# A change to a kernel

A Trainium2 kernel in raw Bass. Each change is traced through the code before it is run; then its result is given, and at the end why.

## The inputs

From the reference program:

~~~python
kernel_name = 'mk_conv_attn_hybrid_d4_conv_nchw512_r4_86b449'
~~~

The reference program's inputs, by name, type and shape:

~~~text
x: float32 [16, 128, 32, 32]
L0_conv_conv_w: float32 [128, 8, 3, 3]
L0_conv_bn1_gamma: float32 [128]
L0_conv_bn1_beta: float32 [128]
L0_conv_bn2_gamma: float32 [128]
L0_conv_bn2_beta: float32 [128]
L0_conv_prelu_a: float32 [128]
L1_conv_w_qkv: float32 [384, 128]
L1_conv_w_dw: float32 [384, 1, 5, 5]
L1_conv_w_pw: float32 [48, 8, 8]
L1_conv_w_proj: float32 [128, 256]
L1_conv_bn_gamma: float32 [128]
L1_conv_bn_beta: float32 [128]
L2_attn_wq_s: float32 [128, 128]
L2_attn_wk_s: float32 [128, 128]
L2_attn_wv_r: float32 [128, 32]
L2_attn_wq_r: float32 [128, 128]
L2_attn_wk_ret: float32 [16, 16]
L2_attn_w_out: float32 [128, 128]
L2_ffn_router_w: float32 [11, 128]
L2_ffn_W1: float32 [6, 128, 341]
L2_ffn_b1: float32 [6, 341]
L2_ffn_W2: float32 [6, 341, 128]
L2_ffn_b2: float32 [6, 128]
L3_attn_Wq: float32 [128, 4096]
L3_attn_bq: float32 [4096]
L3_attn_Wk: float32 [128, 1024]
L3_attn_bk: float32 [1024]
L3_attn_Wv: float32 [128, 1024]
L3_attn_bv: float32 [1024]
L3_attn_Wo: float32 [1024, 128]
L3_attn_bo: float32 [128]
L3_ffn_gate_w: float32 [1, 128, 8]
L3_ffn_experts: float32 [8, 128, 128]
~~~

## The kernel

This version passes the check below. Parts that the changes do not touch are left out, as marked.

~~~python
from contextlib import ExitStack
import concourse.bass as bass
from concourse import mybir
F32 = mybir.dt.float32
BF16 = mybir.dt.bfloat16
ALU = mybir.AluOpType
ACT = mybir.ActivationFunctionType
AX = mybir.AxisListType
C = 128
B = 16
HW = 32
N = HW * HW
T = B * N
CH = 512
# ... lines 15 to 33 left out
    def sb(self, name, shape, dt=F32):
        return self.ctx.enter_context(self.nc.sbuf_tensor(f"{self.tag}_{name}", shape, dt))
# ... lines 36 to 52 left out
def phase_constants(nc, K):
    with Mem(nc, "const") as m:
        s = m.sem("step")
        with nc.Block() as block:
            @block.gpsimd
            def _(g):
                step = Chain(g, s)
                step(g.memset(K["ident"][:, :], 1.0))
                step(g.memset(K["ones"][:, :], 1.0))
# ... lines 62 to 69 left out
def rsqrt_eps(g, step, K, out, var, eps):
    n = out.shape[-1]
    step(g.tensor_scalar(out, var, float(eps), None, ALU.add))
    step(g.tensor_tensor(out, out, K["neghalf"][:, 0:n], ALU.pow))
def phase_conv(nc, K, D, X):
    P = HW + 2
# ... lines 76 to 78 left out
    with Mem(nc, "conv") as m:
# ... lines 80 to 90 left out
        img = [m.sb(f"img{u}", [C, P, P], BF16) for u in range(2)]
# ... lines 92 to 117 left out
        with nc.Block() as block:
# ... lines 119 to 169 left out
            def _(v):
# ... lines 171 to 196 left out
                step(v.tensor_scalar(RDEV, RDEV, M1, None, ALU.subtract))
# ... lines 198 to 207 left out
                step(v.tensor_scalar(BB1, C0, M1, S1, ALU.subtract, ALU.mult))
                step(v.tensor_scalar(BB1, BB1, B1v, None, ALU.add))
# ... lines 210 to 216 left out
                step(v.tensor_scalar(wrow[:, :], wrow[:, :], WM, None, ALU.subtract))
                step(v.reduce_sum(WM, wrow[:, :], AX.X))
                step(v.tensor_scalar(WM, WM, 1.0 / NW, None, ALU.mult))
                step(v.tensor_scalar(wtmp[:, :], wrow[:, :], WM, None, ALU.subtract))
# ... lines 221 to 224 left out
                step(v.tensor_reduce(SW, wrow[:, :], AX.X, ALU.add, apply_absolute_value=True))
# ... lines 226 to 243 left out
                step(v.tensor_scalar(ONEMA, PA, -1.0, 1.0, ALU.mult, ALU.add))
                step(v.tensor_scalar(T2, C0, T2C, None, ALU.add))
                v.sem_inc(coef2_ready, 1)
                with v.Fori(0, B // 2) as i:
                    for u in range(2):
# ... lines 249 to 251 left out
                        v.scalar_tensor_tensor(yb, xb, sm[:, 4, bass.ds(b, 1)], yb, ALU.mult, ALU.add)\
# ... lines 253 to 257 left out
                        v.scalar_tensor_tensor(xb, negpart[u][:, :], ONEMA, xb, ALU.mult, ALU.add)\
# ... lines 259 to 306 left out
SIDE = 36
# ... lines 308 to 311 left out
MARGIN = 1
# ... lines 313 to 315 left out
def tap_weights(w_dw):
# ... lines 317 to 321 left out
    for g, (gy, gx) in enumerate(PLACES):
        for t, (py, px) in enumerate(PATTERN):
            y, x = gy + py, gx + px
            if 0 <= y < 5 and 0 <= x < 5 and (y, x) not in seen:
                seen.add((y, x))
# ... lines 327 to 329 left out
def wait_if(eng, sem, value):
    if not isinstance(value, int) or value > 0:
        eng.wait_ge(sem, value)
# ... lines 333 to 340 left out
SLOT = {0: [("tp", "agg", 0)], 1: [("tp", "agg", 1)], 2: [("tp", "agg", 2)], 3: [("tp", "agg", 3)],
        5: [("vk", "agg")], 7: [("den",), ("nb", 0)],
# ... lines 343 to 356 left out
def phase_linatt(nc, K, D, X):
    with Mem(nc, "la") as m:
# ... lines 359 to 403 left out
        def window(u, p, dy, dx, rows=HW):
            at = MARGIN + dy * SIDE + dx
            return pad[u][:, p, at:at + rows * SIDE].rearrange("c (y x) -> c y x", x=SIDE)[:, :, 0:HW]
# ... lines 407 to 423 left out
        with nc.Block() as block:
# ... lines 425 to 460 left out
            def _(pe):
# ... lines 462 to 471 left out
                def group(b, n, i):
# ... lines 473 to 478 left out
                    at = MARGIN + (gy + 16 * h) * SIDE + gx
                    for j in range(4):
                        view = rep[:, p - 1, j, at:at + 16 * SIDE].rearrange("c (y x) -> c y x", x=SIDE)
# ... lines 482 to 491 left out
                def work(step, b, u, last):
# ... lines 493 to 514 left out
                    elif kind == "den":
# ... lines 516 to 558 left out
            def _(v):
# ... lines 560 to 576 left out
                def work(step, b, u, last):
# ... lines 578 to 597 left out
                    elif kind == "den":
                        v.wait_ge(den_ready, b + 1)
                        v.tensor_scalar(rec[:, :], dp[0:64, :], EPS_ATT, None, ALU.add).then_inc(den_read, 1)
# ... lines 601 to 609 left out
                def tap(b, u, t):
# ... lines 611 to 615 left out
                    else:
                        v.wait_ge(tap_done, TAPS * b + t)
                        v.scalar_tensor_tensor(out, image, taps[:, t:t + 1], out, ALU.mult, ALU.add).then_inc(tap_done, 1)
# ... lines 619 to 691 left out
def phase_linatt_norm(nc, K, D, X):
    with Mem(nc, "lan") as m:
# ... lines 694 to 697 left out
        S, T0, V = (cv[:, i:i + 1] for i in range(3))
# ... lines 699 to 704 left out
        with nc.Block() as block:
# ... lines 706 to 716 left out
            def _(g):
# ... lines 718 to 721 left out
                rsqrt_eps(g, step, K, S, mv[:, 1:2], EPS)
                g.sem_inc(s_ready, 1)
            @block.vector
            def _(v):
# ... lines 726 to 730 left out
                step(v.tensor_mul(S, S, par[:, 0:1]))
                step(v.tensor_mul(T0, S, mv[:, 0:1]))
# ... lines 733 to 740 left out
            def _(a):
                a.wait_ge(coef_ready, 1)
                with a.Fori(0, NT // 2) as i:
                    for u in range(2):
                        a.wait_ge(y_in[u], 16 * i + 16)
                        a.activation(y[u][:, :], y[u][:, :], ACT.Identity, bias=T0, scale=S).then_inc(lin_ready, 1)
# ... lines 747 to 756 left out
class LayerNorm:
    def __init__(self, m, K, X, r=2):
        self.K, self.X, self.r = K, X, r
# ... lines 760 to 795 left out
    def gpsimd(self, g, n, u):
# ... lines 797 to 799 left out
        g.tensor_tensor(rstd, self.mv[u][:, :, 1], self.K["eps"][:, :], ALU.add).then_inc(self.gp, 1)
# ... lines 801 to 827 left out
def phase_attn_prep(nc, K, D, X):
    R = 4
    with Mem(nc, "ap") as m:
# ... lines 831 to 837 left out
        left = [[m.sb(f"left{w}{z}", [C, CH]) for z in range(2)] for w in range(R)]
# ... lines 839 to 848 left out
        with nc.Block() as block:
            @block.sync
            def _(sp):
                for dst, src in ((wq, "wq_s"), (wk, "wk_s"), (wqr, "wq_rT"), (wkr, "wk_retT")):
                    sp.dma_start(dst[:, :], D[src]).then_inc(w_in, 16)
# ... lines 854 to 865 left out
            def _(g):
# ... lines 867 to 871 left out
                def lows(n, w):
                    for z in range(2):
                        g.wait_ge(mid, 2 * n + z + 1)
                        g.tensor_tensor(part[w][:, z, 2, :], left[w][z][:, :], part[w][:, z, 1, :], ALU.subtract).then_inc(low, 1)
# ... lines 876 to 889 left out
                    ln.tensor_back(pe, n, u)
                    if ahead(n):
                        ln.tensor_front(pe, n + 2, u)
                    pe.wait_ge(ln.saved, n + 1)
                    for z, w in enumerate((wq, wk)):
                        wait_if(pe, left1, 2 * n - 1 + z)
                        pe.matmul(pz[z][:, :], w[:, :], xc[u][:, :], start=True, stop=True).then_inc(z_ready, 1)
                    for h in range(2):
                        wait_if(pe, uv_saved, 2 * n - 1 + h)
                        for r in range(2):
                            k = 2 * h + r
                            done = pe.matmul(puv[h][:, r, :], xc[u][:, k * C:(k + 1) * C], wuv[:, :], start=True, stop=True)
                        done.then_inc(uv_ready, 1)
                for n in range(2):
                    ln.tensor_front(pe, n, n)
                over(pe, NCH, step)
            @block.vector
            def _(v):
                step = Chain(v, vec)
                v.wait_ge(w_in, 80)
                v.wait_ge(m_ready, 1)
                step(v.tensor_mul(wkr[:, :], wkr[:, :], mask16[:, :]))
                v.sem_inc(w_ready, 1)
                v.wait_ge(wu_mm, 1)
                v.tensor_copy(wuv[:, 0:C], pw[:, :]).then_inc(w_ready, 1)
                def step(n, w, last):
                    u = w % 2
                    wait_if(v, uv_ready, 2 * n - 2)
                    ln.vector_save(v, n, xc[u][:, :])
                    if not isinstance(n, int) or n > 0:
                        results(n - 1, (w - 1) % R)
                    if ahead(n):
                        ln.vector_stats(v, n + 2, u)
                def results(n, w):
                    for z in range(2):
                        v.wait_ge(high, 2 * n + z + 1)
                        wait_if(v, low, 2 * (n - R) + z + 1)
                        v.scalar_tensor_tensor(left[w][z][:, :], pz[z][:, :], SCALE if z == 0 else 1.0,
                                               part[w][:, z, 0, :], ALU.mult, ALU.subtract).then_inc(left1, 1)
                    for h in range(2):
                        v.wait_ge(uv_ready, 2 * n + h + 1)
                        wait_if(v, u_out[w], 16 // R * (n - w))
                        v.tensor_copy(us[w][:, 2 * h:2 * h + 2, :], puv[h][:, :, :]).then_inc(uv_saved, 1)
                for n in range(2):
                    ln.vector_stats(v, n, n)
                over(v, NCH, step, R, 2)
                results(NCH - 1, R - 1)
            @block.scalar
            def _(a):
                def step(n, w, last):
                    if not isinstance(n, int) or n > 0:
                        mids(n - 1, (w - 1) % R)
                    if not last:
                        ln.scalar(a, n + 1, (w + 1) % 2)
                    if ahead(n, 3):
                        ln.sync(a, n + 3, (w + 1) % 2)
                    for z in range(2):
                        a.wait_ge(z_ready, 2 * n + z + 1)
                        wait_if(a, z_out[w], 16 // R * (n - w))
                        a.activation(part[w][:, z, 0, :], pz[z][:, :], ACT.Copy, scale=SCALE if z == 0 else 1.0).then_inc(high, 1)
                def mids(n, w):
                    for z in range(2):
                        a.wait_ge(left1, 2 * n + z + 1)
                        a.copy(part[w][:, z, 1, :], left[w][z][:, :]).then_inc(mid, 1)
                for n in range(2):
                    ln.sync(a, n, n)
                ln.scalar(a, 0, 0)
                ln.sync(a, 2, 0)
                over(a, NCH, step, R)
                mids(NCH - 1, R - 1)
# ... lines 960 to 965 stand in the diff
EXP_AT = (28, 12)
SUM_AT = (30, 14)
ROWS_AT = (17, 1)
def side_work(k, first, last):
    post = not first
    work = []
    if post:
        if k == ROWS_AT[1]:
            work.append(("rows", 1))
        for n in range(4):
            if k == TOKENS_AT[0] + n:
                work.append(("tokens", 1, n))
        for h in range(2):
            if k == BACK_AT[h]:
                work.append(("back", h))
            if k == WOUT_AT[h]:
                work.append(("wout", h))
    for n in range(4):
        if k == TOKENS_AT[1] + n:
            work.append(("tokens", 0, n))
    if not last:
        if k == ROWS_AT[0]:
            work.append(("rows", 0))
        work += [("max", n) for n in range(QUAD * k, QUAD * k + QUAD)]
    return work
TAIL = ([("tokens", 1, n) for n in range(4)] + [("back", 0), ("wout", 0), ("back", 1), ("wout", 1)])
def phase_attn(nc, K, D, X):
    SIDE0 = MAX_UNITS + 2
    SIDE1 = sum(len(side_work(k, True, False)) for k in range(STEPS))
    SIDE2 = sum(len(side_work(k, False, False)) for k in range(STEPS))
    SIDE3 = sum(len(side_work(k, False, True)) for k in range(STEPS))
    assert SIDE2 % 2 == 0
# ... lines 998 to 1004 stand in the diff
        ub = [m.sb(f"ub{h}", [C, 4, C]) for h in range(2)]
        prod = m.sb("prod", [C, 4, 2 * C])
        oc = m.sb("oc", [C, CH])
        wout = m.sb("wout", [C, C])
        sim = m.sb("sim", [C, 32, 2])
        sm1 = m.sb("sm1", [C, 32])
# ... lines 1011 to 1017 stand in the diff
        num = m.ps("num", [C, CH])
        den = m.ps("den", [C, CH])
        w_in, const_ready = m.sem("w_in"), m.sem("const_ready")
        op_in = [[m.sem(f"op_in{u}{z}") for z in range(2)] for u in range(2)]
        row_in = [[m.sem(f"row_in{u}{z}") for z in range(2)] for u in range(2)]
        u_in = [m.sem("u_in0"), m.sem("u_in1")]
        rv_in = [m.sem("rv_in0"), m.sem("rv_in1")]
        side_ready, side_saved = m.sem("side_ready"), m.sem("side_saved")
        s_ready, p_ready, pv_done = m.sem("s_ready"), m.sem("p_ready"), m.sem("pv_done")
        pair_done, den_done = m.sem("pair_done"), m.sem("den_done")
        num_saved, den_saved = m.sem("num_saved"), m.sem("den_saved")
        row_step, row_ready = m.sem("row_step"), m.sem("row_ready")
# ... lines 1030 to 1035 stand in the diff
            return SIDE2 * b + SIDE0 + SIDE1 - SIDE2
        def is_first(b):
            return isinstance(b, int) and b == 0
        def side_at(b, what, last=False):
            n = 0
            for k in range(STEPS):
                for w in side_work(k, is_first(b), last):
                    n += 1
                    if w == what:
                        return side_base(b) + n
            raise ValueError(what)
        TAIL_BASE = SIDE0 + SIDE1 + SIDE2 * (B - 2) + SIDE3
        def back_at(b, h):
            if isinstance(b, int) and b == B:
                return TAIL_BASE + TAIL.index(("back", h)) + 1
            return side_at(b, ("back", h), isinstance(b, int) and b == B - 1)
        def bank_of(b, at):
            return (SIDE0 + at) % 2 if is_first(b) else (SIDE0 + SIDE1 + at) % 2
        def loads(b, u):
            return 96 * (b - u) + 192
        def rows_count(b, u):
            return 24 * (b - u) + 48
        with nc.Block() as block:
            @block.sync
            def _(sp):
                sp.dma_start(wout[:, :], D["w_out"]).then_inc(w_in, 16)
                def load(b, u, z):
                    for side_of, (dst, terms) in enumerate(((qo[u], Q_TERMS), (ko[u], K_TERMS))):
                        for i, t in enumerate(terms):
                            sp.dma_start(dst[DH * i:DH * i + DH, QUAD * z:QUAD * z + QUAD, :],
                                         D["qk"][side_of, t, 64 * z:64 * z + 64, bass.ds(b * N, N)]
                                         .rearrange("(s d) n -> d s n", d=DH)).then_inc(op_in[u][z], 16)
                def rows(b, u, z):
                    sp.wait_ge(row_ready, 2 * b + z + 1)
                    for t in range(3):
                        sp.dma_start(qo[u][KQ + t:KQ + t + 1, QUAD * z:QUAD * z + QUAD, :], mrow[z][:, t, :])\
                          .then_inc(row_in[u][z], 16)
                def values_of(b, u):
                    sp.dma_start(rvt[u][:, :, :], D["u"][:, bass.ds(8 * b, 8), C:C + RVW]).then_inc(rv_in[u], 16)
                def search_of(b, h):
                    sp.dma_start(ub[h][:, :, :], D["u"][:, bass.ds(8 * b + 4 * h, 4), 0:C]).then_inc(u_in[h], 16)
                for z in range(2):
                    load(0, 0, z)
                values_of(0, 0)
                for z in range(2):
                    load(1, 1, z)
                for z in range(2):
                    rows(0, 0, z)
                def slot(b, u, last):
                    if not last and not is_first(b):
                        sp.wait_ge(s_ready, 64 * b)
                        load(b + 1, 1 - u, 1)
                    if not last:
                        wait_if(sp, pv_done, 32 * b)
                        values_of(b + 1, 1 - u)
                    if not is_first(b):
                        rows(b, u, 1)
                        if not isinstance(b, int) or b > 1:
                            sp.wait_ge(side_ready, side_at(b - 1, ("back", 1)))
                        search_of(b - 1, 1)
                        sp.wait_ge(side_ready, side_at(b, ("back", 0), last))
                    if not last:
                        rows(b + 1, 1 - u, 0)
                    search_of(b, 0)
                    if not isinstance(b, int) or b < B - 2:
                        sp.wait_ge(s_ready, 64 * b + 48)
                        load(b + 2, u, 0)
                over(sp, B, slot)
                sp.wait_ge(side_ready, side_at(B - 1, ("back", 1), True))
                search_of(B - 1, 1)
            @block.gpsimd
            def _(g):
                for u in range(2):
                    g.memset(ko[u][KQ:KM, :, :], 1.0).then_inc(const_ready, 1)
# ... lines 1110 to 1117 stand in the diff
                    heads = prod[:, :, :].rearrange("p i (s d) -> p (i s) d", d=DH)
                    nv = numT[h][:, :, :].rearrange("p i (s r d) -> p (i s) r d", r=RH, d=DH)
                    pv = prod[:, :, :].rearrange("p i (s r d) -> p (i s) r d", r=RH, d=DH)
                    rec = recT[h]
                    if part == 0:
                        g.wait_ge(side_saved, tokens)
                        g.wait_ge(u_in[h], 16 * b + 16)
                        step(g.tensor_tensor(pv, nv, ub[h][:, :, :].rearrange("p i (s o d) -> p (i s) o d", o=1, d=DH)
                                             .to_broadcast([C, 32, RH, DH]), ALU.mult))
                    elif part == 1:
                        for w in (8, 4, 2):
                            step(g.tensor_tensor(heads[:, :, 0:w], heads[:, :, 0:w], heads[:, :, w:2 * w], ALU.add))
                    elif part == 2:
                        step(g.tensor_tensor(sim[:, :, :].rearrange("p s r -> p (s r)"), heads[:, :, 0], heads[:, :, 1], ALU.add))
                        step(g.tensor_tensor(sim[:, :, :], sim[:, :, :],
                                             rec[:, :].rearrange("p (s o) -> p s o", o=1).to_broadcast([C, 32, 2]), ALU.mult))
                        step(g.tensor_tensor(sm1[:, :], sim[:, :, 0], sim[:, :, 1], ALU.subtract))
                        g.sem_inc(sim_ready, 1)
                    elif part == 3:
                        g.wait_ge(e_ready, 2 * b + h + 1)
                        g.tensor_tensor(sm1[:, :], sim[:, :, 0], sim[:, :, 1], ALU.add).then_inc(esum_ready, 1)
                    elif part == 4:
                        g.wait_ge(rsum_ready, 2 * b + h + 1)
                        step(g.tensor_tensor(sm1[:, :], sm1[:, :], rec[:, :], ALU.mult))
                        step(g.tensor_tensor(sim[:, :, :], sim[:, :, :],
                                             sm1[:, :].rearrange("p (s o) -> p s o", o=1).to_broadcast([C, 32, 2]), ALU.mult))
                    elif part == 5:
                        step(g.tensor_tensor(heads, numT[h][:, :, :].rearrange("p i (s d) -> p (i s) d", d=DH),
                                             sim[:, :, :].rearrange("p s (r o) -> p (s r) o", o=1).to_broadcast([C, 64, DH]),
                                             ALU.mult))
                    else:
                        step(g.tensor_tensor(ub[h][:, :, :].rearrange("p i (s d) -> p (i s) d", d=DH),
                                             pv[:, :, 0, :], pv[:, :, 1, :], ALU.add))
                        g.sem_inc(out_ready, 1)
                def slot(b, u, last):
                    post = not is_first(b)
                    for i in range(16):
                        pair(b, i)
                        if i == 0 and post:
                            retrieve(b - 1, 0, 6, None)
                        if 2 <= i <= 8 and post:
                            retrieve(b - 1, 1, i - 2, side_at(b, ("tokens", 1, 3), last))
                        if i >= 10:
                            retrieve(b, 0, i - 10, side_at(b, ("tokens", 0, 3), last))
                over(g, B, slot)
                retrieve(B - 1, 0, 6, None)
                for part in range(7):
                    retrieve(B - 1, 1, part, TAIL_BASE + 4)
            @block.tensor
            def _(pe):
                pe.wait_ge(w_in, 16)
                pe.wait_ge(const_ready, 2)
                def fill(w, b, u, at, bank):
                    wait_if(pe, side_saved, at - 1)
                    kind = w[0]
                    if kind == "max":
                        s, rest = divmod(w[1], 16)
                        i, h = divmod(rest, 2)
                        return pe.matmul(side[bank][:, :], qo[1 - u][0:KQ, s, i * C:(i + 1) * C],
                                         ko[1 - u][0:KQ, s, h * CH:(h + 1) * CH], start=True, stop=True)
                    if kind == "rows":
                        z = w[1]
                        pe.wait_ge(row_step, 4 * (2 * (b + 1 - z) + z) + 1)
                        return pe.matmul(side[bank][0:32, 0:C], negmax[:, 32 * z:32 * z + 32], K["ident"][:, :], start=True, stop=True)
                    if kind == "tokens":
                        h, n = w[1], w[2]
                        pe.wait_ge(num_saved, 4 * (b - h) + 2 * h + 2)
                        pe.wait_ge(den_saved, 4 * (b - h) + 2 * h + 2)
                        for q in range(4):
                            last = pe.transpose(side[bank][:, q * C:(q + 1) * C], sums[:, q, n * C:(n + 1) * C], K["ident"][:, :])
                        return last
                    if kind == "back":
                        h = w[1]
                        pe.wait_ge(out_ready, 2 * b + h - 1)
                        for r in range(4):
                            last = pe.transpose(side[bank][:, r * C:(r + 1) * C], ub[h][:, r, :], K["ident"][:, :])
                        return last
                    pe.wait_ge(side_saved, back_at(b, w[1]))
                    return pe.matmul(side[bank][:, :], wout[:, :], oc[:, :], start=True, stop=True)
                def scores(b, u, k, hp):
                    g, j = divmod(k, 8)
                    half, quad = divmod(g, 2)
                    wait_if(pe, p_ready, 64 * b + 2 * k - 1 + hp)
                    if j == 0 and half == 0 and hp == 0:
                        pe.wait_ge(row_in[u][quad], rows_count(b, u))
                    for i in range(2):
                        s = QUAD * quad + 2 * hp + i
                        last = pe.matmul(S[hp][:, i, :], ko[u][:, s, j * C:(j + 1) * C],
                                         qo[u][:, s, half * CH:(half + 1) * CH], start=True, stop=True)
                    last.then_inc(s_ready, 1)
                def values(b, u, k):
                    g, j = divmod(k, 8)
                    if k == 0:
                        pe.wait_ge(rv_in[u], 8 * (b - u) + 16)
                    if j == 0:
# ... lines 1213 to 1219 stand in the diff
                    j = (k - 2) % 8
                    if j == 0:
# ... lines 1222 to 1228 stand in the diff
                    pe.wait_ge(op_in[0][z], 192)
                    for n in range(64 * z, 64 * z + 64):
                        fill(("max", n), -1, 1, n + z, (n + z) % 2).then_inc(side_ready, 1)
                    fill(("rows", z), z - 1, 1, 64 + 65 * z, (64 + 65 * z) % 2).then_inc(side_ready, 1)
                def slot(b, u, last):
                    first = is_first(b)
                    at = 0
                    if first:
                        for k in range(2):
                            for hp in range(2):
                                scores(b, u, k, hp)
                    for k in range(STEPS):
                        if not last and k % 16 == 0:
                            pe.wait_ge(op_in[1 - u][k // 16], loads(b + 1, 1 - u))
                        work = side_work(k, first, last)
                        for part in range(3):
                            for w in work[(part * len(work) + 1) // 3:((part + 1) * len(work) + 1) // 3]:
                                fill(w, b, u, side_base(b) + at, bank_of(b, at)).then_inc(side_ready, 1)
                                at += 1
                            if part < 2:
                                if k + 2 < STEPS:
                                    scores(b, u, k + 2, part)
                                elif not last:
                                    scores(b + 1, 1 - u, k + 2 - STEPS, part)
                        values(b, u, k)
                        if k % 2 == 0 and not (first and k == 0):
                            totals(b, k)
                over(pe, B, slot)
                totals(B, 0)
                for at, w in enumerate(TAIL):
                    fill(w, B, 0, TAIL_BASE + at, (TAIL_BASE + at) % 2).then_inc(side_ready, 1)
            @block.vector
            def _(v):
                def drain(w, b, u, at, bank):
                    kind = w[0]
                    v.wait_ge(side_ready, at + 1)
                    if kind == "max":
                        n = w[1]
                        v.reduce_max(mx[:, n // 2, n % 2:n % 2 + 1], side[bank][:, :], AX.X).then_inc(side_saved, 1)
                        if n % 64 == 63:
                            z = n // 64
                            v.wait_ge(side_saved, at + 1)
                            v.tensor_reduce(negmax[:, 32 * z:32 * z + 32], mx[:, 32 * z:32 * z + 32, :], AX.X, ALU.max, negate=True)\
                             .then_inc(row_step, 1)
                    elif kind == "rows":
                        z = w[1]
                        of, of_u = (b + 1, 1 - u) if z == 0 else (b, u)
                        base = 4 * (2 * of + z)
# ... lines 1277 to 1289 stand in the diff
                        if n == 0:
                            wait_if(v, out_ready, 2 * b - 1 - h)
                        v.tensor_copy(numT[h][:, n, :], side[bank][:, 0:2 * C])
                        v.reciprocal(recT[h][:, 8 * n:8 * n + 8], side[bank][:, 2 * C::32]).then_inc(side_saved, 1)
                    elif kind == "back":
                        v.tensor_copy(oc[:, :], side[bank][:, :]).then_inc(side_saved, 1)
                    else:
                        xb = X[:, bass.ds((b - 1) * N + w[1] * CH, CH)]
                        v.tensor_tensor(xb, xb, side[bank][:, :], ALU.add).then_inc(side_saved, 1)
                def invert(job):
                    v.wait_ge(esum_ready, job + 1)
                    v.reciprocal(sm1[:, :], sm1[:, :]).then_inc(rsum_ready, 1)
                for z in range(2):
                    for n in range(64 * z, 64 * z + 64):
                        drain(("max", n), -1, 1, n + z, (n + z) % 2)
                    drain(("rows", z), z - 1, 1 - z, 64 + 65 * z, (64 + 65 * z) % 2)
                def slot(b, u, last):
                    first = is_first(b)
                    at = 0
                    for k in range(STEPS):
                        if k == SUM_AT[1] and not first:
                            invert(2 * b - 1)
                        if k == SUM_AT[0]:
                            invert(2 * b)
                        for w in side_work(k, first, last):
                            drain(w, b, u, side_base(b) + at, bank_of(b, at))
                            at += 1
                over(v, B, slot)
                for at, w in enumerate(TAIL):
                    if w == ("back", 1):
                        invert(2 * B - 1)
                    drain(w, B, 0, TAIL_BASE + at, (TAIL_BASE + at) % 2)
            @block.scalar
            def _(a):
                def exps(b, k):
                    if k % 2 == 0:
# ... lines 1326 to 1332 stand in the diff
                        a.wait_ge(pv_done, 32 * b + 8 * g + 8)
                        if quad == 0 and (half or not is_first(b)):
                            a.wait_ge(side_ready, side_at(b, ("tokens", 1 - half, 3), isinstance(b, int) and b == B - 1))
                        a.copy(sums[:, quad, :], num[:, :]).then_inc(num_saved, 1)
                    else:
                        a.wait_ge(den_done, 16 * b + 4 * g + 4)
                        a.copy(sums[:, 2 + quad, :], den[:, :]).then_inc(den_saved, 1)
                def softmax2(job):
                    a.wait_ge(sim_ready, job + 1)
                    a.activation(sim[:, :, 0], sm1[:, :], ACT.Relu, scale=-1.0).then_inc(far_ready, 1)
                    a.activation(sim[:, :, 1], sm1[:, :], ACT.Relu).then_inc(far_ready, 1)
                    a.wait_ge(far_ready, 2 * job + 2)
                    a.activation(sim[:, :, :], sim[:, :, :], ACT.Exp, scale=-SCALE).then_inc(e_ready, 1)
                def slot(b, u, last):
                    first = is_first(b)
                    if first:
                        exps(b, 0)
                    for k in range(STEPS):
                        if k % 8 < 2 and (k >= 8 or not first):
                            if k >= 8:
                                save(b, k // 8 - 1, k % 8)
                            else:
                                save(b - 1, 3, k % 8)
                        if k + 1 < STEPS:
                            exps(b, k + 1)
                        elif not last:
                            exps(b + 1, 0)
                        if k == EXP_AT[1] and not first:
                            softmax2(2 * b - 1)
                        if k == EXP_AT[0]:
                            softmax2(2 * b)
                over(a, B, slot)
                for what in range(2):
                    save(B - 1, 3, what)
                softmax2(2 * B - 1)
def phase_norm(nc, K, X, Y, tag, tokens=None):
    with Mem(nc, tag) as m:
        R = 4
        ln = LayerNorm(m, K, X, R)
        tok_out = [m.sem(f"tok_out{u}") for u in range(R)]
        with nc.Block() as block:
            @block.sync
            def _(sp):
                over(sp, NCH, lambda n, u, last: ln.sync(sp, n, u), R)
            @block.gpsimd
            def _(g):
                over(g, NCH, lambda n, u, last: ln.gpsimd(g, n, u), R)
            @block.scalar
            def _(a):
                def step(n, u, last):
                    if tokens is None:
                        ln.scalar(a, n, u)
                        return
                    wait_if(a, tok_out[u], 16 // R * (n - u))
                    ln.scalar(a, n, u)
                    a.wait_ge(ln.xt_ready, n + 1)
                    a.dma_start(tokens[bass.ds(n * CH, CH), :].rearrange("(r p) c -> p r c", p=C), ln.xt[u][:, :, :])\
                     .then_inc(tok_out[u], 16)
                over(a, NCH, step, R)
                if tokens is not None:
                    for u in range(R):
                        a.wait_ge(tok_out[u], 16 * NCH // R)
            @block.tensor
            def _(pe):
                def step(n, u, last):
                    ln.tensor_back(pe, n, u)
                    if ahead(n, R):
                        ln.tensor_front(pe, n + R, u)
                for n in range(R):
                    ln.tensor_front(pe, n, n)
                over(pe, NCH, step, R)
# ... lines 1404 to 1425 left out
def phase_router(nc, K, D, Y, wcol, b2w):
    with Mem(nc, "rt") as m:
# ... lines 1428 to 1447 left out
        NM, SUM, V1, V2, R1, S = (cv[:, i:i + 1] for i in range(6))
        with nc.Block() as block:
            @block.sync
            def _(sp):
                for dst, src in ((rw, "router_wT"), (pwx, "pwx"), (pw6, "pw6"), (b2, "ffn_b2")):
                    sp.dma_start(dst[:, :], D[src]).then_inc(w_in, 16)
# ... lines 1454 to 1471 left out
            def _(a):
                a.wait_ge(max_ready, 1)
                a.activation(p[:, :], pl[:, :], ACT.Exp, bias=NM, accum_out=SUM).then_inc(act, 1)
            @block.vector
            def _(v):
# ... lines 1477 to 1489 left out
                for value, onehot in ((V1, oh1), (V2, oh2)):
# ... lines 1491 to 1494 left out
                    step(v.scalar_tensor_tensor(p[:, :], onehot[:, :], -2.0, p[:, :], ALU.mult, ALU.add))
                step(v.tensor_add(S, V1, V2))
                step(v.reciprocal(S, S))
                step(v.tensor_mul(V1, V1, S))
                step(v.tensor_mul(V2, V2, S))
                step(v.tensor_scalar(t1[:, :], oh1[:, :], V1, None, ALU.mult))
                step(v.scalar_tensor_tensor(t1[:, :], oh2[:, :], V2, t1[:, :], ALU.mult, ALU.add))
# ... lines 1502 to 1513 left out
def phase_ffn(nc, K, D, X, Y, wcol, b2w):
    R = 4
    LEAD = 2
    with Mem(nc, "ff") as m:
# ... lines 1518 to 1527 left out
        with nc.Block() as block:
# ... lines 1529 to 1568 left out
            def _(v):
# ... lines 1570 to 1574 left out
                def batch(b, u, last):
                    for half in range(2):
                        v.wait_ge(h_used, ITEMS * b + FT * (half + 1))
                        xb = X[:, bass.ds(b * N + half * CH, CH)]
                        v.scalar_tensor_tensor(xb, po[half][:, :], b2w[:, bass.ds(b, 1)], xb, ALU.add, ALU.add)\
# ... lines 1580 to 1586 left out
def phase_gqa(nc, K, D, X, Y):
    GH = G8 * H4
    TL = N // C
    with Mem(nc, "gq") as m:
# ... lines 1591 to 1623 left out
        with nc.Block() as block:
            @block.sync
            def _(sp):
                for dst, src in ((wk, "Wk"), (wqT, "WqT"), (wvT, "WvT"), (wo, "Wo")):
                    sp.dma_start(dst[:, :, :], D[src]).then_inc(w_in, 16)
                for dst, src in ((bkT, "bkT"), (bvT, "bvT"), (bqT, "bqT"), (bo, "bo")):
                    sp.dma_start(dst[:, :], D[src]).then_inc(w_in, 16)
# ... lines 1631 to 1635 left out
            def _(pe):
# ... lines 1637 to 1652 left out
                pe.matmul(pc[:, :], K["ones"][:, :], bk_[:, :, :].rearrange("p i b -> p (i b)"), start=True, stop=True).then_inc(prep_mm, 1)
# ... lines 1654 to 1661 left out
                def sums(b):
                    pe.wait_ge(w_ready, b + 1)
                    pe.matmul(pws[:, :, :], K["ones"][:, :], sc[:, :, :], start=True, stop=True).then_inc(ws_mm, 1)
# ... lines 1665 to 1678 left out
            def _(a):
                with a.Fori(0, B) as b:
                    a.wait_ge(sub_ready2, b + 1)
                    a.activation(sc[:, :, :], sc[:, :, :], ACT.Exp, scale=C ** -0.5).then_inc(e_ready, 1)
            @block.vector
            def _(v):
# ... lines 1685 to 1691 left out
                step0(v.tensor_tensor(ksum[:, :, :], pc[:, 0:G8 * B].rearrange("p (g b) -> p g b", b=B),
                                      bkT[:, :].rearrange("p (g o) -> p g o", o=1).to_broadcast([C, G8, B]), ALU.add))
# ... lines 1694 to 1705 left out
                for dst, src in ((sw, pa), (sb_, pc)):
                    for h in range(H4):
                        step0(v.tensor_copy(dst[:, :, h * G8:(h + 1) * G8],
                                            src[:, :].rearrange("p (g h b) -> p h b g", h=H4, b=B)[:, h, :, :]))
                v.sem_inc(prep_done, 1)
                scv = sc[:, :, :].rearrange("p t (h g) -> p (t h) g", g=G8)
                def below_max(b, st):
                    v.wait_ge(s_mm, b + 1)
                    wait_if(v, ws_mm, b)
                    v.tensor_tensor(sc[:, :, :], psc[:, :, :], sb_[:, bass.ds(b, 1), :].to_broadcast([C, TL, GH]), ALU.add)\
# ... lines 1716 to 1718 left out
                    v.tensor_tensor(scv, scv, red[:, :].rearrange("p (t o) -> p t o", o=1).to_broadcast([C, TL * H4, G8]),
                                    ALU.subtract).then_inc(sub_ready2, 1)
# ... lines 1721 to 1740 left out
                def step(b, u, last):
# ... lines 1742 to 1748 left out
                    for h in range(2):
                        v.wait_ge(o_mm, 2 * b + h + 1)
                        xb = X[:, bass.ds(b * N + h * CH, CH)]
                        v.scalar_tensor_tensor(xb, po[h][:, :], bias[u][:, :], xb, ALU.add, ALU.add).then_inc(x_ready, 1)
# ... lines 1753 to 1758 left out
def phase_route(nc, K, D, Y, ids, ws):
    with Mem(nc, "sk") as m:
# ... lines 1761 to 1781 left out
        before = m.sb("before", [C, E8, NT])
# ... lines 1783 to 1805 left out
        def flat(bank):
            return bank[:, :, :].rearrange("p t e -> p (t e)")
# ... lines 1808 to 1811 left out
        with nc.Block() as block:
# ... lines 1813 to 1837 left out
            def _(pe):
# ... lines 1839 to 1857 left out
                for i in range(ITERS):
                    pe.wait_ge(v_ready, i + 1)
                    pe.matmul(pr[:, :], K["ones"][:, :], part[:, :], start=True, stop=True).then_inc(pe_s, 1)
# ... lines 1861 to 1876 left out
                for e in range(E8):
                    h, at = e // 4, slice((e % 4) * C, (e % 4 + 1) * C)
                    for bank, source in ((pp, onehot), (pq, upto), (pw, wE)):
                        last = pe.transpose(flat(bank[h])[:, at], source[:, e, :], K["ident"][:, :])
# ... lines 1881 to 1894 left out
            def _(v):
# ... lines 1896 to 1918 left out
                step(v.tensor_tensor(tmp[:, :, :], bc_t(ss[:, :]), tmp[:, :, :], ALU.subtract))
                step(v.tensor_tensor(tmp[:, :, :], tmp[:, :, :], bc_t(uu[:, :]), ALU.mult))
                step(v.tensor_scalar(tmp[:, :, :], tmp[:, :, :], -1.0, 1.0, ALU.mult, ALU.add))
                step(v.tensor_tensor(tmp[:, :, :], tmp[:, :, :], cg[:, :, :], ALU.subtract))
                step(v.scalar_tensor_tensor(tmp[:, :, :].rearrange("p t e -> p (t e)"), cg[:, :, :].rearrange("p t e -> p (t e)"), 0.5,
                                            tmp[:, :, :].rearrange("p t e -> p (t e)"), ALU.is_gt, ALU.mult))
                step(v.tensor_tensor(cg[:, :, :], cg[:, :, :], tmp[:, :, :], ALU.add))
# ... lines 1926 to 1937 left out
                step(v.tensor_scalar(need[:, :], cnt[:, :], -1.0, float(TOP), ALU.mult, ALU.add))
# ... lines 1939 to 1944 left out
                for e in range(E8):
                    step(v.tensor_tensor_scan(cum[:, e, :], tot[:, :, e], zero[:, :], 0.0, ALU.add, ALU.add))
                for h in range(2):
                    step(v.tensor_tensor(tot[:, 64 * h:64 * h + 64, :], pp[h][:, :, :], tot[:, 64 * h:64 * h + 64, :], ALU.subtract))
                step(v.tensor_tensor(tot[:, :, :], tot[:, :, :], cum[:, :, :].rearrange("p e t -> p t e"), ALU.add))
                step(v.tensor_tensor(tot[:, :, :], tot[:, :, :], bc_e(need[:, :]), ALU.is_lt))
                step(v.tensor_tensor(tot[:, :, :], tot[:, :, :], mask[:, :, :], ALU.mult))
                step(v.tensor_tensor(G[:, :, :], G[:, :, :], tot[:, :, :], ALU.add))
                step(v.reduce_sum(uu[:, :], G[:, :, :], AX.X))
                step(v.tensor_scalar(uu[:, :], uu[:, :], 1.0, None, ALU.add))
# ... lines 1955 to 1961 left out
                for h in range(2):
                    tiles = slice(64 * h, 64 * h + 64)
                    step(v.tensor_copy(tot[:, tiles, :], pq[h][:, :, :]))
                    step(v.tensor_tensor(upto[:, :, tiles], pp[h][:, :, :].rearrange("p t e -> p e t"),
                                         mask[:, tiles, :].rearrange("p t e -> p e t"), ALU.add))
                for e in range(E8):
                    step(v.tensor_tensor_scan(cum[:, e, :], tot[:, :, e], zero[:, :], 0.0, ALU.add, ALU.add))
                step(v.tensor_scalar(before[:, :, :], cum[:, :, :], slot[:, :], None, ALU.is_le))
                step(v.tensor_tensor(onehot[:, :, 1:NT], before[:, :, 0:NT - 1], before[:, :, 1:NT], ALU.subtract))
                step(v.tensor_scalar(onehot[:, :, 0:1], before[:, :, 0:1], -1.0, 1.0, ALU.mult, ALU.add))
# ... lines 1972 to 1975 left out
                step(v.tensor_scalar(rank[:, :], base[:, :], -1.0, slot[:, :], ALU.mult, ALU.add))
                v.wait_ge(pe_s, ITERS + 3)
                for h in range(2):
                    four = slice(4 * h, 4 * h + 4)
                    for dst, bank in ((onehotT[:, four, :], pp), (rows[:, four, 0, :], pq), (rows[:, four, 1, :], pw)):
                        step(v.tensor_copy(dst, flat(bank[h]).rearrange("p (k n) -> p k n", n=C)))
# ... lines 1982 to 1987 left out
                step(v.scalar_tensor_tensor(ids[:, :], tile_of[:, :], float(C), tok[:, :], ALU.mult, ALU.add))
# ... lines 1989 to 1993 left out
def phase_experts(nc, K, D, X, ids, ws):
    TI = N // C
    with Mem(nc, "ex") as m:
# ... lines 1997 to 2009 left out
        with nc.Block() as block:
            @block.gpsimd
            def _(g):
# ... lines 2013 to 2015 left out
                for e in range(E8):
# ... lines 2017 to 2019 left out
                    g.indirect_dma_start(D["res"], bass.IndirectOffsetOnAxis(ap=ids[:, e:e + 1], axis=0), give[:, e, :], None,
                                         compute_op=ALU.add).then_inc(added, 16)
# ... lines 2022 to 2050 left out
            def _(v):
# ... lines 2052 to 2057 left out
                def step(b, u, last):
                    for h in range(2):
                        v.wait_ge(x_mm, 2 * b + h + 1)
                        xb = X[:, bass.ds(b * N + h * CH, CH)]
                        v.tensor_tensor(xb, xb, px[u][h][:, :, :].rearrange("p r c -> p (r c)"), ALU.add).then_inc(x_ready, 1)
# ... lines 2063 to 2071 left out
def build(nc, D):
    with ExitStack() as ctx:
        def sb(name, shape, dt=F32):
            return ctx.enter_context(nc.sbuf_tensor(name, shape, dt))
        K = {"ident": sb("ident", [C, C]), "ones": sb("ones", [C, C]),
# ... lines 2077 to 2159 left out
~~~

## The check

Each version is built for the chip and then run in the instruction-level simulator with its race detector on. The run must end, and the outputs must be finite and agree with the reference within bounds. A version can fail by a data race, a semaphore race, a deadlock, NaN or inf, wrong values, a read of memory that it has not written, or a refusal by the build. The simulator fills memory that was never written with NaN and refuses most reads of bytes that still belong to an earlier tile. The race detector takes semaphore waits and drains, with what follows from them, as order. Queue order serves between TensorE's matmuls and transposes, except in the row-tile case below; on another engine it does not order a compute instruction's write after an earlier compute instruction's read, whatever the distance. It also counts as data races, when nothing orders them, two engines on one PSUM bank and 32-partition quadrant, reads included; two matmuls from different row tiles of one tiling mode into one bank and quadrant; and two Pool instructions in which different Q7 cores both read or both write the same 16 partitions, the cores being counted from each operand's start partition. A wait on an engine's compute instruction covers its earlier compute instructions. Most reads of SBUF or PSUM bytes last written under another tensor's name are refused, padding included.

## Change 1, to the kernel above

~~~diff
--- before.py
+++ after.py
@@ -960,6 +960,8 @@
 STEPS = 32
 MAX_UNITS = 128
 QUAD = 4
+SLOTS = 4
+SKEW = 4
 TOKENS_AT = (2, 18)
 BACK_AT = (5, 22)
 WOUT_AT = (6, 23)
@@ -998,7 +1000,7 @@
     with Mem(nc, "at") as m:
         qo = [m.sb(f"qo{u}", [KM, SH, N], BF16) for u in range(2)]
         ko = [m.sb(f"ko{u}", [KM, SH, N], BF16) for u in range(2)]
-        P = [m.sb(f"P{u}", [C, QUAD, CH]) for u in range(4)]
+        P = m.sb("P", [C, QUAD, SLOTS * CH + SKEW])
         sums = m.sb("sums", [C, 4, CH])
         numT = [m.sb(f"numT{h}", [C, 4, 2 * C]) for h in range(2)]
         recT = [m.sb(f"recT{h}", [C, 32]) for h in range(2)]
@@ -1011,7 +1013,6 @@
         mx = m.sb("mx", [C, SH * 8, 2])
         negmax = m.sb("negmax", [C, SH * 8])
         rvt = [m.sb(f"rvt{u}", [C, 8, RVW]) for u in range(2)]
-        mleft = m.sb("mleft", [32, C])
         mrow = [m.sb(f"mrow{z}", [32, 3, C], BF16) for z in range(2)]
         side = [m.ps(f"side{u}", [C, CH]) for u in range(2)]
         S = [m.ps(f"S{u}", [C, 2, CH]) for u in range(2)]
@@ -1030,6 +1031,9 @@
         far_ready = m.sem("far_ready")
         post_step, sim_ready, e_ready, esum_ready, rsum_ready, out_ready = (
             m.sem(x) for x in ("post_step", "sim_ready", "e_ready", "esum_ready", "rsum_ready", "out_ready"))
+        def slot_of(k):
+            at = k % SLOTS * CH
+            return P[:, :, at:at + CH]
         def side_base(b):
             if isinstance(b, int) and b == 0:
                 return SIDE0
@@ -1110,8 +1114,8 @@
                 def pair(b, i):
                     g.wait_ge(p_ready, 64 * b + 4 * i + 4)
                     g.wait_ge(pv_done, 32 * b + 2 * i + 1)
-                    a = 2 * i % 4
-                    g.tensor_tensor(P[a][:, :, :], P[a][:, :, :], P[a + 1][:, :, :], ALU.add).then_inc(pair_done, 1)
+                    a = 2 * i % SLOTS
+                    g.tensor_tensor(slot_of(a), slot_of(a), slot_of(a + 1), ALU.add).then_inc(pair_done, 1)
                 def retrieve(b, h, part, tokens):
                     done = (0, 1, 4, 7, 7, 9, 10)[part]
                     step = Chain(g, post_step, 11 * (2 * b + h) + done)
@@ -1213,7 +1217,7 @@
                         wait_if(pe, num_saved, 4 * b + g)
                     pe.wait_ge(p_ready, 64 * b + 2 * k + 2)
                     for i in range(QUAD):
-                        last = pe.matmul(num[32 * i:32 * i + 32, :], rvt[u][:, j, :], P[k % 4][:, i, :],
+                        last = pe.matmul(num[32 * i:32 * i + 32, :], rvt[u][:, j, :], slot_of(k)[:, i, :],
                                          start=(j == 0), stop=(j == 7))
                     last.then_inc(pv_done, 1)
                 def totals(b, k):
@@ -1222,7 +1226,7 @@
                         wait_if(pe, den_saved, 4 * b + k // 8)
                     pe.wait_ge(pair_done, 16 * b + k // 2)
                     for i in range(QUAD):
-                        last = pe.matmul(den[32 * i:32 * i + 32, :], K["ones"][:, 0:32], P[(k - 2) % 4][:, i, :],
+                        last = pe.matmul(den[32 * i:32 * i + 32, :], K["ones"][:, 0:32], slot_of(k - 2)[:, i, :],
                                          start=(j == 0), stop=(j == 6))
                     last.then_inc(den_done, 1)
                 for z in range(2):
@@ -1277,13 +1281,14 @@
                         src = side[bank][0:32, 0:C]
                         if not isinstance(of, int) or of > 0:
                             v.wait_ge(row_in[1 - of_u][z], rows_count(of - 1, 1 - of_u))
+                        left = side[bank][0:32, C:2 * C]
                         v.tensor_copy(mrow[z][:, 0, :], src).then_inc(row_step, 1)
                         v.wait_ge(row_step, base + 2)
-                        v.tensor_tensor(mleft[:, :], src, mrow[z][:, 0, :], ALU.subtract).then_inc(row_step, 1)
+                        v.tensor_tensor(left, src, mrow[z][:, 0, :], ALU.subtract).then_inc(row_step, 1)
                         v.wait_ge(row_step, base + 3)
-                        v.tensor_copy(mrow[z][:, 1, :], mleft[:, :]).then_inc(row_step, 1)
+                        v.tensor_copy(mrow[z][:, 1, :], left).then_inc(row_step, 1)
                         v.wait_ge(row_step, base + 4)
-                        v.tensor_tensor(mrow[z][:, 2, :], mleft[:, :], mrow[z][:, 1, :], ALU.subtract).then_inc(row_ready, 1)
+                        v.tensor_tensor(mrow[z][:, 2, :], left, mrow[z][:, 1, :], ALU.subtract).then_inc(row_ready, 1)
                         v.sem_inc(side_saved, 1)
                     elif kind == "tokens":
                         h, n = w[1], w[2]
@@ -1326,7 +1331,7 @@
                         wait_if(a, den_done, 16 * b + k // 2 - 1)
                     for hp in range(2):
                         a.wait_ge(s_ready, 64 * b + 2 * k + hp + 1)
-                        a.activation(P[k % 4][:, 2 * hp:2 * hp + 2, :], S[hp][:, :, :], ACT.Exp).then_inc(p_ready, 1)
+                        a.activation(slot_of(k)[:, 2 * hp:2 * hp + 2, :], S[hp][:, :, :], ACT.Exp).then_inc(p_ready, 1)
                 def save(b, g, what):
                     half, quad = divmod(g, 2)
                     if what == 0:
~~~

### Trace

**Step 1. Hunks in order.**
- Constants: adds `SLOTS = 4` and `SKEW = 4`.
- Allocation: four SBUF tensors `P0..P3` of `[C, 4, 512]` F32 become one `P` of `[C, 4, 2052]` F32.
- Allocation: SBUF `mleft` `[32, C]` is removed.
- Helper: `slot_of(k)` returns `P[:, :, at:at + CH]` with `at = k % 4 * 512`.
- Pool `pair`: operands become `slot_of(a)` and `slot_of(a + 1)`; semaphores are untouched.
- PE `values`: the moving operand becomes `slot_of(k)[:, i, :]`.
- PE `totals`: the moving operand becomes `slot_of(k - 2)[:, i, :]`.
- DVE `rows` drain: `mleft` becomes `left = side[bank][0:32, C:2 * C]`, a PSUM region in bank `side0` or `side1`. `row_step`, `row_ready` and `side_saved` keep their increments.
- ACT `exps`: the destination becomes `slot_of(k)[:, 2 * hp:2 * hp + 2, :]`.

**Step 2. Space.** Per partition the old P took 4·4·512·4 = 32768 bytes. The new one takes 4·2052·4 = 32832. Growth is 64 bytes, against 512 released with `mleft`. PSUM allocation does not change. No space fault arises.

**Step 3. Do the slots overlap or leave the tensor?** Slot starts are 0, 512, 1024 and 1536, so the last slot ends at 2048 of 2052. For fixed quad i the row starts at 2052·i; slot 3 of quad i ends at 2052·i + 2048, below the next quad's start. The slots are disjoint in bytes although their spans interleave. Columns 2048..2051 are never read, so padding cannot bring NaN in. Starts are whole F32 elements, and partitions come from dim 0 only, so later steps stay within one row.

**Step 4. Does each reader hit the writer's slot?**
- k = 0: `exps` writes slot 0 in two halves, quads 0-1 and 2-3, and `values(b, u, 0)` waits for `p_ready` 64b + 2, then reads slot 0.
- Pair i = 0 has a = 0: it reads slots 0 and 1 after `p_ready` 64b + 4 and writes slot 0. Pair i = 1 has a = 2: slots 2 and 3, both inside range.
- `totals(b, 2)` reads slot 0 after `pair_done` 16b + 1. `totals(b, 4)` reads slot 2.
- `totals(b, 0)` uses k - 2 = -2, and -2 % 4 = 2, the slot of pair 15 (a = 30 % 4 = 2). `totals(B, 0)` does the same.

The mapping equals the old modulo 4 mapping everywhere. The WAR protection of a slot is in `exps`: its `den_done` wait is printed and the start of that block is left out, but the diff alters none of its waits. Byte for byte the dependencies are the old ones, so this part closes by `at = k % SLOTS * CH`.

**Step 5. Are the `left` operands legal?** The tensor is F32 in PSUM, so the DVE writes 4-byte words. The first subtract takes `src` from PSUM and `mrow[z][:, 0, :]` from SBUF. The second takes `left` from PSUM and `mrow[z][:, 1, :]` from SBUF. The Trainium skill's PSUM page allows VectorE one tensor input from PSUM, and each instruction has exactly one. All start at partition 0. Columns 128..255 do not overlap `src` at 0..127. The `mrow` outputs are BF16, but in SBUF. Legal.

**Step 6. Who writes `left` before it is read?** The `rows` matmul fills only `[0:32, 0:C]`. The subtract writes columns C:2C, then `v.wait_ge(row_step, base + 3)` precedes the copy that reads them. The last subtract also follows that wait. No unwritten read occurs.

**Step 7. Is the DVE's write to `left` ordered after the bank's earlier use?** For unit at = 64 (z = 0, bank 0), the previous use of bank 0 is unit 62, drained by `reduce_max(...).then_inc(side_saved, 1)`, giving 63. PE's fill of unit 64 runs `wait_if(pe, side_saved, at - 1)` with value 63, and the drain waits for `side_ready` 65. Through PE, the old read and old matmul both precede the subtract. That side closes.

**Step 8. Is the bank released only after the last read of `left`?** The drain ends:

`v.wait_ge(row_step, base + 4)`
`v.tensor_tensor(mrow[z][:, 2, :], left, mrow[z][:, 1, :], ALU.subtract).then_inc(row_ready, 1)`
`v.sem_inc(side_saved, 1)`

Before the change, that final subtract read `mleft` in SBUF, and the last PSUM read was the first subtract, covered by `wait_ge(row_step, base + 3)`. The bank was idle when `sem_inc` was issued. Now the final subtract reads the bank itself, and its completion is announced only by `row_ready`. DVE does not wait for `row_ready` before the standalone `sem_inc`.

Can the standalone increment stand for completion? The PSUM page of the Trainium skill says a semaphore increment carried by a sequencer instruction fires once earlier ones are dispatched, not completed; a completion signal belongs on the engine instruction or on a drain. Neither is present.

**Step 9. Run the numbers.** The first rows drain is at = 64, bank 64 % 2 = 0. Drains 0..63 gave `side_saved` 64, and the standalone increment makes it 65.
- PE's unit 65 is `("max", 64)`, bank 1, waiting for 64: no conflict with bank 0.
- PE's unit 66 is `("max", 65)`: at = 65 + 1 = 66, bank 66 % 2 = 0. It waits for `side_saved` ≥ 65, met by exactly that `sem_inc`. It then writes `side[0][:, :]`, all 512 columns and 128 partitions.

The subtract may still be reading `side[0][0:32, 128:256]`. These share bytes, bank and quadrant 0. Could another wait protect it? A `max` fill has no wait besides `side_saved`; it uses neither `row_ready` nor `row_step`. The SP queue waits for `row_ready` in `rows`, but PE's unit 66 does not depend on those transfers. DVE's unit 65 reduction would raise the count to 66, which the wait for 65 does not need. Nothing closes the gap.

**Step 10. Does it recur?** For z = 1, at = 129 and bank 129 % 2 = 1. `SIDE0` = 130, so unit 131 is back in bank 1 and waits for 130, again the bare increment. The in-loop `rows` units, at k = 17 and k = 1, go through the same drain and release, so each has the same hole with the unit two places later.

**Step 11. Do counts or values change elsewhere?** `row_step` still gains one from negmax and three from the drain per job, matching base + 2..4. `side_saved` gains one per unit. No deadlock appears, and the subtraction arithmetic stays F32.

**Step 12. Weighing.** The P relayout holds. The `rows` drain gives the PSUM bank back with an increment that does not follow the last subtract's completion. The first exposed pair is DVE's read of `left` at unit 64 against PE's matmul at unit 66, a missing order on every schedule. Wrong values would be only a possible consequence. The forecast is a data race report on `side0`; the remaining doubt is whether the detector credits a bare `sem_inc` with the engine work before it.

Verdict before the run: it fails with a data race (chance of passing: 12 in 100).

### Result

The version failed with a data race.

~~~text
PsumBankConflict: PSUM bank conflict (core 0): PE WRITE(at_side0) and the earlier DVE READ(at_side0) both use PSUM bank 0, partitions 0-31, and nothing orders them: the earlier instruction is DVE instruction #1447 and engine PE is only synchronized with DVE instructions through #1446.
Prior Instruction I-12738 : DVE TensorTensor wait:S[at_row_step]>=4 out=[dt.bfloat16@at_mrow0_set+256:[[384, 32], [1, 128]]] in=[dt.float32@at_side0_set+128:[[512, 32], [1, 128]], dt.bfloat16@at_mrow0_set+128:[[384, 32], [1, 128]]] op=AluOpType.subtract  update:S[at_row_ready]++1
Current Instruction I-7066 :  PE Matmult wait:S[at_side_saved]>=65 out=[dt.float32@at_side0_set:[[512, 128], [1, 512]]] in=[dt.bfloat16@at_ko0_set+4608:[[8192, 96], [1, 512]], dt.bfloat16@at_qo0_set+4096:[[8192, 96], [1, 128]]] start_tensor_calc=True stop_tensor_calc=True tile_size=(128, 128) tile_position=(0, 0)  update:S[at_side_ready]++1
~~~

## Trying a fix

Steps 8 and 9 found this fault: DVE #1447, the last subtract, reads `at_side0_set+128` and updates only `at_row_ready`; the bare `side_saved` increment leaves PE synchronized through #1446. PE's `at_side_saved` >= 65 passes on it. The release must follow `row_ready` 2 * of + z + 1.

~~~diff
--- before.py
+++ after.py
@@ -1290,4 +1290,5 @@
                         v.wait_ge(row_step, base + 4)
                         v.tensor_tensor(mrow[z][:, 2, :], left, mrow[z][:, 1, :], ALU.subtract).then_inc(row_ready, 1)
+                        v.wait_ge(row_ready, 2 * of + z + 1)
                         v.sem_inc(side_saved, 1)
                     elif kind == "tokens":
~~~

Jobs run in the order 2 * of + z, from 0, and each adds one to `row_ready`, so the new wait is met exactly by its own subtract and cannot deadlock. `side_saved` then covers the last bank read, at all rows drains. No count or allocation changes. The remaining risk is the relaid `P`: the first failure came in the preamble, before any use of it, so its interleaved slots have not been tested; their waits are unchanged. Chance of passing: 88 in 100.

The patched version passed the check.

The run confirms that the wait at the `rows` drain removes the reported conflict and that the relaid `P` and `left` pass as a whole; the patched version was not run on a chip. The patch cures the fault and keeps all of the change. DVE now issues its later drains only after the last subtract has completed. No hunk of the change was tested alone.

## Why change 1 failed

Deciding rule: the PSUM page of the Trainium skill says that an increment on a trailing nop is not a completion signal; the checker agrees for a bare `sem_inc` with neither a wait for the engine instruction before it nor a drain in between. Before the change the last bank read was the first subtract, covered by `v.wait_ge(row_step, base + 3)`. On a chip the same overlap can raise `PSUM_COLLISION` and return wrong data, and the matmul also overwrites columns 128 to 255. How often it would strike is not run.

The trace in hindsight. The forecast was right, by the real cause. Steps 8 and 9 decided it. The counts of step 10 hold: `SIDE0` is 130 and unit 131 waits for 130 in bank 1; those later pairs were not reached by the failing run, and the patched version passed with the wait in all of them.

Step 4 is false in "the start of that block is left out": `if k % 2 == 0:` and `wait_if(a, den_done, 16 * b + k // 2 - 1)` are both printed, with nothing between them. Its conclusion holds.

The result settles the doubt of step 12: the checker does not credit a bare `sem_inc` with the DVE instruction before it. The run of the patched version showed no second fault.

To carry over. When scratch data moves from SBUF into a shared PSUM bank, find the engine's new last access to the bank and check that the release semaphore follows that access's completion; a bare `sem_inc` after it, with neither a wait for it nor a drain in between, does not.
